# A change to a kernel

A Trainium2 kernel in raw Bass. Each change is traced through the code before it is run; then its result is given, and at the end why.

## The inputs

The reference program's inputs, by name, type and shape:

~~~text
x: float32 [8, 256, 288]
cond_1152: float32 [8, 288]
L0_cond_qkv_w: float32 [288, 864]
L0_cond_qkv_b: float32 [864]
L0_cond_proj_w: float32 [288, 288]
L0_cond_proj_b: float32 [288]
L0_cond_fc1_w: float32 [288, 1152]
L0_cond_fc1_b: float32 [1152]
L0_cond_fc2_w: float32 [1152, 288]
L0_cond_fc2_b: float32 [288]
L0_cond_ada_w: float32 [288, 1728]
L0_cond_ada_b: float32 [1728]
L1_cond_g1: float32 [1]
L1_cond_g2: float32 [1]
L1_cond_qkv_w: float32 [864, 288]
L1_cond_qkv_b: float32 [864]
L1_cond_qg: float32 [1]
L1_cond_kg: float32 [1]
L1_cond_proj_w: float32 [288, 288]
L1_cond_proj_b: float32 [288]
L1_cond_fc1_w: float32 [1152, 288]
L1_cond_fc1_b: float32 [1152]
L1_cond_fc2_w: float32 [288, 1152]
L1_cond_fc2_b: float32 [288]
L1_cond_ada_w: float32 [1728, 288]
L1_cond_ada_b: float32 [1728]
~~~

## The kernel

This version passes the check below. Parts that the changes do not touch are left out, as marked.

~~~python
from contextlib import ExitStack
import numpy as np
import concourse.bass as bass
from concourse import mybir
F32 = mybir.dt.float32
F32R = mybir.dt.float32r
U32 = mybir.dt.uint32
I32 = mybir.dt.int32
ALU = mybir.AluOpType
ACT = mybir.ActivationFunctionType
AX = mybir.AxisListType
P = 128
NB = 8
NU = 2 * NB
TOK = 256
NT = TOK // P
D = 288
H = 16
# ... lines 19 to 34 stand in the diff
EPS1 = 1e-12
EXP_SET, GELU_SETS = "exp_and_others", ("gelu_and_others", "gelu_apprx_tanh_and_others")
M0, M1, S0, S1, V0, V1, W0, W1 = range(8)
PASSES = ((0, 0, P), (1, 1, P), (0, 3, P), (1, 4, P), (3, 0, P), (4, 1, P), (2, 2, KREM))
COL_BLOCKS = ((0, BLK), (BLK, 2 * BLK), (2 * BLK, 3 * BLK), (3 * BLK, 4 * BLK), (4 * BLK, QKW))
def wait(eng, sem, value):
    if value > 0:
        eng.wait_ge(sem, value)
def is_unit(u):
    return 0 <= u < NU
def layer_of(u):
    return u // NB
def n_half(u):
# ... lines 48 to 53 stand in the diff
VAR_BASE = [sum(VAR_STEPS[:q]) for q in range(len(NORMS))]
def build(nc, A, out):
    with ExitStack() as ctx:
        sb = lambda name, shape, dt=F32: ctx.enter_context(nc.sbuf_tensor(name, shape, dt))
        sem = lambda name: ctx.enter_context(nc.semaphore(name))
# ... lines 59 to 75 stand in the diff
        xp = sb("xp", [P, NT, D])
        xr = sb("xr", [P, 2, NT, D])
        bn = sb("bn", [P, 2, NT, 6])
        mv = sb("mv", [P, 2, NT, 2])
        vtmp = sb("vtmp", [P, 2, NT])
        vtmp2 = sb("vtmp2", [P, 2, NT])
        rstd = sb("rstd", [P, 2, NT])
        z = sb("z", [P, NT, ZW])
# ... lines 84 to 87 left out
        res = sb("res", [P, NT, D])
        stack = sb("stack", [P, 2, 2, H // 2 * TOK], F32R)
        qk_h = sb("qk_h", [P, 5 * TOK], F32R)
        qk_l = sb("qk_l", [P, 5 * TOK], F32R)
        qk_row = sb("qk_row", [P, NT, QKW])
        sq = sb("sq", [P, QKW])
        ss = sb("ss", [P, NT, 2 * H])
        rs = sb("rs", [P, NT, 2 * H])
        rt = sb("rt", [P, NT, 2 * H])
        mx = sb("mx", [P, NT * H])
        nm = sb("nm", [2 * H, TOK], F32R)
        prob = sb("prob", [P, RING, 2 * TOK])
        v_sb = sb("v_sb", [P, 2, NT * H, 32])
        o_sb = sb("o_sb", [P, 4, TOK])
        rcp = sb("rcp", [P, NT, H])
        o_row = sb("o_row", [P, NT, ZW])
        with ExitStack() as at:
            sw = lambda name, shape, dt=F32R: at.enter_context(nc.sbuf_tensor(name, shape, dt))
            wqkv = sw("wqkv", [P, 5, 3 * D])
            wproj = sw("wproj", [P, 5, D])
            w1 = sw("w1", [P, 5, F])
            w2 = sw("w2", [P, 2, NM, D])
            g_hi = sw("g_hi", [P, NM, TOK])
            g_lo = sw("g_lo", [P, NM, TOK])
            g_y = sw("g_y", [P, 2, 3, TOK], F32)
        with ExitStack() as at:
            sw = lambda name, shape: at.enter_context(nc.sbuf_tensor(name, shape, F32))
            wqkv_raw = sw("wqkv_raw", [P, 5, 3 * D])
            wproj_raw = sw("wproj_raw", [P, 5, D])
            w1_raw = sw("w1_raw", [P, 5, F])
            w2_raw = sw("w2_raw", [P, 2, NM, D])
# ... lines 119 to 130 stand in the diff
        ps = ctx.enter_context(nc.psum_tensor("ps", [P, 8, 512], F32))
# ... lines 132 to 142 stand in the diff
        wt_done, wr_done = sem("wt_done"), sem("wr_done")
        xp_in, xr_in = sem("xp_in"), [sem("xr_in0"), sem("xr_in1")]
        gate_a_in, gate_m_in = sem("gate_a_in"), sem("gate_m_in")
        stack_in, nm_in, v_in = ([sem(f"{s}{p}") for p in range(2)] for s in ("stack_in", "nm_in", "v_in"))
        v_out, stored = sem("v_out"), sem("stored")
        bn_done, aggr_done, var_done, rstd_done = (sem(s) for s in ("bn_done", "aggr_done", "var_done", "rstd_done"))
        z_done, zt_ps, y_done, hi_done, rem_done, lo_done = (
            sem(s) for s in ("z_done", "zt_ps", "y_done", "hi_done", "rem_done", "lo_done"))
        qk_ps, qkr_ps, qkh_done, qkl_done = (sem(s) for s in ("qk_ps", "qkr_ps", "qkh_done", "qkl_done"))
        row_done, sq_done, ss_done, rs_chain, norm_done, ht_ps = (
            sem(s) for s in ("row_done", "sq_done", "ss_done", "rs_chain", "norm_done", "ht_ps"))
        v_ps, v_done = sem("v_ps"), sem("v_done")
        ordq_done, ordk_done, wide_done = sem("ordq_done"), sem("ordk_done"), sem("wide_done")
        mx_ps, mx_done, nt_ps, nm_done = (sem(s) for s in ("mx_ps", "mx_done", "nt_ps", "nm_done"))
        sc_ps, exp_done, av_ps, osb_done = (sem(s) for s in ("sc_ps", "exp_done", "av_ps", "osb_done"))
        ot_ps, rcp_done, orow_done, or_ps, ohi_done, olo_done = (
            sem(s) for s in ("ot_ps", "rcp_done", "orow_done", "or_ps", "ohi_done", "olo_done"))
        pj_ps, gated_done, x_att = (sem(s) for s in ("pj_ps", "gated_done", "x_att"))
        f1_ps, gelu_done, ghi_done, glo_done = (sem(s) for s in ("f1_ps", "gelu_done", "ghi_done", "glo_done"))
        f2_ps, f2g_done, x_mlp = (sem(s) for s in ("f2_ps", "f2g_done", "x_mlp"))
        def q_of(u, phase):
            return NORM_AT[("attention", "mlp")[phase], u]
        def stacked(u):
            if layer_of(u) == 0:
                return stack_in[0], 16 * STACK_DMAS * (u + 1)
            return stack_in[u % 2], 16 * STACK_DMAS * ((u - NB) // 2 + 1 + (NB if u % 2 == 0 else 0))
        block = ctx.enter_context(nc.Block())
# ... lines 170 to 181 stand in the diff
            def load_xp(u):
                b = u % NB
                if u > 0:
                    sp.wait_ge(z_done, 4 * q_of(u - 1, 0) + 4)
                for half in range(NT):
                    if layer_of(u) == 0:
                        src = A["x"][b, P * half:P * half + P, :].rearrange("(j r) d -> r j d", r=H)
                    else:
                        sp.wait_ge(stored, 16 * (b + 1))
                        src = x_mid[b, P * half:P * half + P, :]
                    sp.dma_start(xp[:, half, :], src).then_inc(xp_in, 16)
            def load_xr(u):
# ... lines 194 to 196 left out
                src = A["x"] if layer_of(u) == 0 else x_mid
                sp.dma_start(xr[:, u % 2, :, :], src[b].rearrange("(t p) d -> p t d", p=P)).then_inc(xr_in[u % 2], 16)
# ... lines 199 to 204 left out
            def store_x(u):
                to = x_mid if layer_of(u) == 0 else out
                sp.wait_ge(x_mlp, 2 * u + 2)
                sp.dma_start(to[u % NB].rearrange("(t p) d -> p t d", p=P), xr[:, u % 2, :, :]).then_inc(stored, 16)
            def store_gates(layer):
                sp.wait_ge(rows_set, 2 * layer + 2)
                wait(sp, tanh_done, layer)
                sp.dma_start(gates_dram[layer].rearrange("b g d -> b (g d)"), ada_rows[layer]).then_inc(gates_out, 16)
            def stack_rows(u, side):
# ... lines 214 to 219 left out
                sp.wait_ge(qkh_done, 3 * u + 1 + side)
                for half in range(2):
                    for part, tile in enumerate((qk_h, qk_h, qk_l) if side == 0 else (qk_h, qk_l, qk_h)):
                        if tile is qk_l:
                            sp.wait_ge(qkl_done, 3 * u + 1 + side)
                        rows = slice(64 * half + DH * part, 64 * half + DH * part + DH)
                        cols = tile[0:BLK, 2 * TOK * side:2 * TOK * (side + 1)]
                        if layer_of(u) == 0:
                            to = stack[rows, par, side, 0:14 * P].rearrange("d (h a t) -> d h a t", h=7, a=2)
                            src = cols.rearrange("r (a f t) -> r a f t", a=2, f=2)[:, :, half, :]
                        else:
                            to = stack[rows, par, side, 0:7 * TOK].rearrange("d (h t) -> d h t", h=7)
                            src = cols[:, half * TOK:(half + 1) * TOK]
                        sp.dma_start(to.bitcast(F32), src.bitcast(F32)).then_inc(stacked(u)[0], 16)
            def stack_tail(u):
# ... lines 235 to 237 left out
                for side in range(2):
                    for half in range(2):
                        for part, tile in enumerate((qk_h, qk_h, qk_l) if side == 0 else (qk_h, qk_l, qk_h)):
                            rows = slice(64 * half + DH * part, 64 * half + DH * part + DH)
                            if layer_of(u) == 0:
                                to = stack[rows, par, side, 14 * P:16 * P].rearrange("d (h t) -> d h t", h=2)
                                src = tile[2 * DH * side:2 * DH * (side + 1), 4 * TOK + half * P:4 * TOK + (half + 1) * P]
                            else:
                                to = stack[rows, par, side, 7 * TOK:8 * TOK]
                                src = tile[2 * DH * side + half:2 * DH * (side + 1):2, 4 * TOK:5 * TOK]
                            sp.dma_start(to.bitcast(F32), src.bitcast(F32)).then_inc(stacked(u)[0], 16)
            def max_rows(u):
                par = u % 2
                sp.wait_ge(nm_done, u + 1)
                for half in range(2):
                    if layer_of(u) == 0:
                        row, src = stack[64 * half + KMAX:64 * half + KSUM, 1, 0, :], nm[H * half:H * half + H, 0:P]
                    else:
                        row, src = stack[64 * half + KMAX:64 * half + KSUM, par, 0, :], nm[8 * half:8 * half + 8, :]
                    sp.dma_start(row.bitcast(F32), src.bitcast(F32)).then_inc(nm_in[par], 16)
            def clear_pattern(u):
# ... lines 259 to 262 left out
                for half in range(2):
                    sp.dma_start(stack[64 * half + KDATA:64 * half + KMAX, u % 2, 1, :].rearrange("p (h t) -> p h t", t=P).bitcast(F32),
                                 apart_r[:, 2, :].unsqueeze(1).to_broadcast([8, H, P]).bitcast(F32)).then_inc(zero_in, 16)
            def v_to_groups(u):
# ... lines 267 to 269 left out
                for half in range(2):
                    sp.dma_start(v_dram[par].rearrange("(j f r) d -> f r j d", f=2, r=H)[half], v_row[:, half, :]).then_inc(v_out, 16)
                sp.wait_ge(v_out, 32 * u + 32)
                wait(sp, av_ps, 4 * (u - 1))
# ... lines 274 to 288 stand in the diff
                    sp.dma_start(stack[64 * half + KDATA:64 * half + KMAX, 0, side, :].rearrange("p (h t) -> p h t", t=P).bitcast(F32),
                                 apart_r[:, side, :].unsqueeze(1).to_broadcast([8, H, P]).bitcast(F32)).then_inc(fill_in, 16)
                sp.dma_start(stack[64 * half + KMAX:64 * half + KSUM, 0, 1, :].rearrange("p (h t) -> p h t", t=P).bitcast(F32),
                             ones_r[0:1, :].unsqueeze(1).to_broadcast([1, H, P]).bitcast(F32)).then_inc(fill_in, 16)
            def step(n):
# ... lines 294 to 296 left out
                if is_unit(X) and layer_of(X) == 1:
                    if X - NB < 2:
                        clear_pattern(X)
                    stack_rows(X, 0)
                    stack_rows(X, 1)
# ... lines 302 to 312 stand in the diff
                    sp.wait_ge(f2_ps, 2 * NB)
                    load_w2(1)
                if is_unit(O):
                    load_gate_m(O)
# ... lines 317 to 322 left out
                if is_unit(S):
                    load_xr(S)
                if is_unit(R) and layer_of(R) == 0:
# ... lines 326 to 341 stand in the diff
                    store_gates(1)
                    sp.wait_ge(gates_out, 32)
            for n in range(-2, NU + 2):
# ... lines 345 to 347 left out
        def _(pool):
            def norm_scale(u, phase):
                q = q_of(u, phase)
                k = phase
                pool.wait_ge(aggr_done, 2 * q + 2)
                if layer_of(u) == 0:
                    pool.tensor_tensor(vtmp[:, k, :], mv[:, k, :, 1], floor[:, :], ALU.add).then_inc(var_done, 1)
                    pool.wait_ge(var_done, VAR_BASE[q] + 1)
                else:
                    pool.tensor_tensor(vtmp2[:, k, :], mv[:, k, :, 0], mv[:, k, :, 0], ALU.mult).then_inc(var_done, 1)
                    pool.wait_ge(var_done, VAR_BASE[q] + 1)
                    pool.tensor_tensor(vtmp2[:, k, :], vtmp2[:, k, :], mv[:, k, :, 1], ALU.add).then_inc(var_done, 1)
# ... lines 360 to 363 left out
            def h_lo(u, phase):
# ... lines 365 to 368 left out
            def add_attention(u, t):
# ... lines 370 to 372 left out
                pool.tensor_tensor(xr[:, u % 2, t, :], xr[:, u % 2, t, :], res[:, t, :], ALU.add).then_inc(x_att, 1)
            def add_mlp(u, t):
                pool.wait_ge(f2g_done, 2 * u + t + 1)
                pool.tensor_tensor(xr[:, u % 2, t, :], xr[:, u % 2, t, :], res[:, t, :], ALU.add).then_inc(x_mlp, 1)
# ... lines 377 to 380 left out
            def qk_norm(u, t):
# ... lines 382 to 384 left out
                scale = rs[:, t, 0:28].rearrange("p (b h) -> p b h", b=4)
                pool.tensor_tensor(main, main, scale.unsqueeze(2).to_broadcast([P, 4, DH, 7]), ALU.mult)
                rest = qk_row[:, t, 4 * BLK:QKW].rearrange("p (s d i) -> p s d i", s=2, d=DH)
                scale = rs[:, t, 28:32].rearrange("p (s i) -> p s i", s=2)
                pool.tensor_tensor(rest, rest, scale.unsqueeze(2).to_broadcast([P, 2, DH, 2]), ALU.mult).then_inc(norm_done, 1)
            def blocks_low(raw, w, layer, hi, lo):
                for blk in range(2):
                    pool.wait_ge(hi, 2 * layer + blk + 1)
# ... lines 393 to 398 left out
            def step(n):
# ... lines 400 to 431 left out
                if n == -2:
                    blocks_low(wproj_raw, wproj, 0, wp_hi, wp_lo)
                if n == -1:
                    blocks_low(w1_raw, w1, 0, w1_hi, w1_lo)
# ... lines 436 to 439 left out
            pool.memset(neg_half[:, :], -0.5).then_inc(pool_set, 1)
            pool.wait_ge(pool_set, 1)
            pool.memset(stack[:, 0, :, :].rearrange("p a t -> p (a t)").bitcast(F32), 0.0)
            pool.memset(v_sb[:, :, :, DH + 1:32].rearrange("p a t e -> p (a t) e"), 0.0)
            pool.memset(v_sb[:, :, :, DH:DH + 1].rearrange("p a t e -> p (a t) e"), 1.0).then_inc(set_up, 1)
            blocks_low(wqkv_raw, wqkv, 0, wq_hi, wq_lo)
            for n in range(-2, NU + 2):
# ... lines 447 to 454 stand in the diff
                    end = min(c + QKW, width)
                    wait(act, wr_done, tmp)
                    act.activation(sq[0:KREM, 0:end - c].bitcast(F32R), raw[0:KREM, 2, c:end], ACT.Copy).then_inc(wt_done, 1)
                    tmp += 1
            def w2_high(layer):
                act.wait_ge(w2_in, 48 * (layer + 1))
                for c in range(3):
                    m = slice(3 * c, 3 * c + 3)
                    act.activation(w2[:, 0, m, :], w2_raw[:, 1, m, :], ACT.Copy).then_inc(w2_hi, 1)
            def modulate(u, phase):
                q = q_of(u, phase)
                wait(act, rem_done, q)
                wait(act, lo_done, q)
                act.wait_ge(mod_set, (1 if phase == 0 else 2) if layer_of(u) == 0 else 3)
                for blk in range(3):
                    rows = P if blk < 2 else 3 * REM
                    act.wait_ge(zt_ps, 2 * q + (1 if blk < 2 else 2))
                    src = ps[0:rows, M0, blk * TOK:(blk + 1) * TOK] if blk < 2 else ps[0:rows, M1, 0:TOK]
                    b = u % NB
                    act.activation(y[0:rows, blk, :], src, ACT.Identity, bias=mod[0:rows, layer_of(u), 2 * phase, blk, b:b + 1],
                                   scale=mod[0:rows, layer_of(u), 2 * phase + 1, blk, b:b + 1]).then_inc(y_done, 1)
            def qk_high(u, part):
# ... lines 477 to 482 left out
                rows, cols = (BLK, 2 * TOK) if part < 2 else (4 * DH, TOK)
                bank = (S0, S1, S0)[part] if layer_of(u) == 0 else W1
                act.activation(qk_h[0:rows, 2 * TOK * part:2 * TOK * part + cols], ps[0:rows, bank, 0:cols], ACT.Copy,
                               scale=qk_gain[0:rows, layer_of(u), part:part + 1]).then_inc(qkh_done, 1)
# ... lines 487 to 500 left out
            def values_out(u, t):
# ... lines 502 to 505 left out
                else:
                    wait(act, av_ps, 4 * (u - 1))
                    act.activation(v_sb[:, u % 2, t * H:(t + 1) * H, 0:DH],
                                   ps[:, (V0, V1)[t], 0:D].rearrange("p (h d) -> p h d", h=H), ACT.Copy).then_inc(v_done, 1)
# ... lines 510 to 541 left out
            def negate_max(u):
                act.wait_ge(nt_ps, u + 1)
                wait(act, nm_in[(u - 1) % 2], 32 * ((u - 1) // 2 + 1) if u > 0 else 0)
                rows, cols = (2 * H, P) if layer_of(u) == 0 else (H, TOK)
                act.activation(nm[0:rows, 0:cols], ps[0:rows, M0, 0:cols], ACT.Copy, scale=-1.0).then_inc(nm_done, 1)
# ... lines 547 to 555 left out
            def step(n):
# ... lines 557 to 587 left out
                if is_unit(S):
                    o_copy(S, 1)
                chunk(6)
# ... lines 591 to 603 stand in the diff
                if is_unit(S):
                    o_copy(S, 2)
                if is_unit(X) and layer_of(X) == 0:
# ... lines 607 to 629 left out
                if is_unit(O):
                    g_high(O, 2)
                if G == 7:
# ... lines 633 to 648 stand in the diff
        def _(dve):
            def blocks_rest(raw, w, tmp, width):
                for c in range(0, width, QKW):
                    end = min(c + QKW, width)
                    tmp += 1
                    dve.wait_ge(wt_done, tmp)
                    dve.scalar_tensor_tensor(out=w[0:KREM, 2, c:end], in0=sq[0:KREM, 0:end - c], scalar=mask_w[0:KREM, 0:1],
                                             in1=raw[0:KREM, 2, c:end], op0=ALU.mult, op1=ALU.add).then_inc(wr_done, 1)
            def conditions(layer, part):
                dve.wait_ge(ada_ps, 1 if (layer, part) == (0, 0) else 3 * layer + 3)
# ... lines 659 to 691 stand in the diff
                    if phase == 0:
                        if t == 0:
                            dve.wait_ge(xp_in, 32 * (u + 1))
                        src = xp[:, t, :]
                    else:
                        dve.wait_ge(x_att, 2 * u + t + 1)
                        src = xr[:, u % 2, t, :]
                    dve.bn_stats(bn[:, phase, t, :], src).then_inc(bn_done, 1)
                for t in range(NT):
                    dve.wait_ge(bn_done, 2 * q + t + 1)
                    dve.bn_aggr(mv[:, phase, t, :], bn[:, phase, t, :]).then_inc(aggr_done, 1)
            def normalize(u, phase):
                q = q_of(u, phase)
                dve.wait_ge(rstd_done, q + 1)
                wait(dve, zt_ps, 2 * q)
                for t in range(NT):
                    src = xp[:, t, :] if phase == 0 else xr[:, u % 2, t, :]
                    rest = z[:, t, 2 * P:ZW].rearrange("p (a r) -> p a r", a=3)
                    wide = src[:, 2 * P:D].unsqueeze(1).to_broadcast([P, 3, REM])
                    for to, x_in in ((z[:, t, 0:2 * P], src[:, 0:2 * P]), (rest, wide)):
                        if layer_of(u) == 0:
                            ins = dve.tensor_scalar(to, x_in, mv[:, phase, t, 0:1], rstd[:, phase, t:t + 1],
                                                    ALU.subtract, ALU.mult)
# ... lines 715 to 717 left out
            def h_hi(u, phase):
# ... lines 719 to 724 left out
                dve.tensor_copy(hs[:, phase, 0:3, :], y[:, :, :]).then_inc(hi_done, 1)
# ... lines 726 to 729 left out
            def qk_low(u, part):
                dve.wait_ge(qkh_done, 3 * u + part + 1)
                rows, cols = (BLK, 2 * TOK) if part < 2 else (4 * DH, TOK)
                bank = (S0, S1, S0)[part] if layer_of(u) == 0 else W1
                at = slice(2 * TOK * part, 2 * TOK * part + cols)
                dve.scalar_tensor_tensor(out=qk_l[0:rows, at], in0=ps[0:rows, bank, 0:cols],
                                         scalar=qk_gain[0:rows, layer_of(u), part:part + 1], in1=qk_h[0:rows, at].bitcast(F32),
                                         op0=ALU.mult, op1=ALU.subtract).then_inc(qkl_done, 1)
# ... lines 738 to 768 left out
            def maxima(u, e):
# ... lines 770 to 772 left out
                src = ps[:, (M0, M1)[e % 2], :]
# ... lines 774 to 822 left out
            def step(n):
# ... lines 824 to 883 left out
                if n == -2:
                    blocks_rest(wproj_raw, wproj, 2, D)
                    conditions(0, 1)
                    gate_rows(0)
                if n == -1:
# ... lines 889 to 917 stand in the diff
            dve.scalar_tensor_tensor(out=b2[0:2, :, :].rearrange("p a d -> p (a d)"), in0=sq[0:2, 0:2 * D], scalar=mask_b[0:2, 0:1],
                                     in1=b2_raw, op0=ALU.mult, op1=ALU.add).then_inc(b2_chain, 1)
            for n in range(-2, NU + 2):
                step(n)
        @block.tensor
# ... lines 923 to 931 stand in the diff
                    phases = (1,)
                else:
                    phases = (0, 1) if part == 0 else ()
# ... lines 935 to 941 stand in the diff
                    for kind in range(2 * phase, 2 * phase + 2):
                        for blk in range(3):
# ... lines 944 to 950 stand in the diff
                if phases:
                    ins.then_inc(ada_ps, 1)
                if part == 1:
# ... lines 954 to 960 stand in the diff
            def transpose_z(u, phase):
                q = q_of(u, phase)
                pe.wait_ge(z_done, 4 * q + 4)
                wait(pe, y_done, 3 * q)
                for blk in range(2):
                    for t in range(NT):
                        ins = pe.transpose(ps[:, M0, blk * TOK + t * P:blk * TOK + (t + 1) * P],
                                           z[:, t, blk * P:(blk + 1) * P], ident[:, :])
                ins.then_inc(zt_ps, 1)
                for t in range(NT):
                    ins = pe.transpose(ps[0:3 * REM, M1, t * P:(t + 1) * P],
                                       z[:, t, 2 * P:ZW], ident[:, :])
                ins.then_inc(zt_ps, 1)
            def o_transpose(u):
                pe.wait_ge(osb_done, 4 * u + 4)
                pe.wait_ge(v_done, 2 * min(u + 3, NU))
                for t in range(NT):
                    for g in range(4):
                        ins = pe.transpose(ps[:, (V0, V1)[t], g * P:(g + 1) * P], o_sb[:, g, t * P:(t + 1) * P], ident[:, :])
# ... lines 980 to 998 left out
            def project(u, t):
# ... lines 1000 to 1004 left out
                rows_product((M0, M1)[t], 1, t, wproj, slice(0, D)).then_inc(pj_ps, 1)
            def qk_block(u, i):
                lo, hi = COL_BLOCKS[i]
                at = (S0, 0) if i in (0, 4) else (S0, TOK) if i == 1 else (S1, 0) if i == 2 else (S1, TOK)
                to = ps[0:hi - lo, at[0], at[1]:at[1] + TOK]
# ... lines 1010 to 1026 left out
            def heads_transpose(u, part):
# ... lines 1028 to 1034 left out
                for i in ((0, 1) if part < 2 else (0,)):
                    lo, hi = COL_BLOCKS[2 * part + i]
# ... lines 1037 to 1082 left out
            def scores(u, k):
                par = u % 2
                base = n_half(u)
                if k == 0:
                    pe.wait_ge(nm_in[par], 32 * (u // 2 + 1))
                    last = min(u + 1, NU - 1)
# ... lines 1089 to 1111 left out
            def prob_v(u, g):
# ... lines 1113 to 1123 left out
                if layer_of(u) == 0:
                    pe.wait_ge(exp_done, base + 2 * g + 2)
                    for half in range(2):
                        for c in range(4):
                            to = ps[32 * c:32 * c + 32, bank, at:at + TOK].rearrange("p (h f j) -> p f h j", f=2, j=8)[:, half, :, :]
# ... lines 1129 to 1171 left out
            def step(n):
# ... lines 1173 to 1258 left out
                if is_unit(X):
                    transpose_max(X)
                if n == -2:
                    condition(0, 1)
# ... lines 1263 to 1270 stand in the diff
def kernel(**inputs):
    import concourse.bacc as bacc
    from concourse.bass_utils import run_bass_kernel_spmd as run
    a = {k: np.asarray(v) for k, v in inputs.items()}
    f32 = np.float32
    def blocks(w):
        t = np.zeros((P, 3, w.shape[1]), f32)
        t[:, 0], t[:, 1] = w[0:P], w[P:2 * P]
# ... lines 1279 to 1334 stand in the diff
    build(nc, A, out)
    r = run(nc, [{f"in_{k}": v for k, v in ins.items()}], core_ids=[0])
    return r.results[0]["out"]
~~~

## The check

Each version is built for the chip and then run in the instruction-level simulator with its race detector on. The run must end, and the outputs must be finite and agree with the reference within bounds. A version can fail by a data race, a semaphore race, a deadlock, NaN or inf, wrong values, a read of memory that it has not written, or a refusal by the build. The simulator fills memory that was never written with NaN and refuses most reads of bytes that still belong to an earlier tile.

## Change 1, to the kernel above

~~~diff
--- before.py
+++ after.py
@@ -19,16 +19,22 @@
 DH = D // H
 F = 4 * D
 NM = F // P
+BH = 7
+GH, NG = 4, 4
+TG = 8
+NGT = TOK // TG
 REM = D - 2 * P
 ZW = 2 * P + 3 * REM
 KREM = 3 * REM + 2
-BLK = 7 * DH
+BLK = BH * DH
 QKW = 2 * D
 KDATA = 3 * DH
 KMAX = KDATA + 8
 KSUM = KMAX + 1
 RING = 8
-ADA = 6 * D
+ADA_KIND = 2 * P + 3 * REM
+ADA = 4 * ADA_KIND + 2 * D
+COND = 6 * D
 STACK_DMAS = 24
 BIG = 2.0 ** 100
 EPS0 = 1e-6
@@ -48,6 +54,14 @@
     return 8 * u if u <= NB else 8 * NB + 16 * (u - NB)
 def n_chunks(u):
     return 4 if layer_of(u) == 0 else 8
+def proj_rows():
+    rows = [(3, 0, 0, 0, 4, 0, DH), (3, 72, 1, 0, 3, 0, DH), (3, 126, 1, 3, 1, 0, 2),
+            (4, 0, 1, 3, 1, 2, 16), (4, 16, 2, 0, 4, 0, DH), (4, 88, 3, 0, 2, 0, DH), (4, 124, 3, 2, 1, 0, 4)]
+    for r in range(3):
+        rows += [(2, REM * r, 3, 2, 1, 4, 14), (2, REM * r + 14, 3, 3, 1, 0, DH)]
+    return rows
+PROJ_ROWS = proj_rows()
+WQ_DMAS, WP_DMAS, W_DMAS = 9, len(PROJ_ROWS) + 2, 3
 NORMS = [key for n in range(-2, NU + 2) for key in (("attention", n + 2), ("mlp", n - 1)) if is_unit(key[1])]
 NORM_AT = {key: q for q, key in enumerate(NORMS)}
 VAR_STEPS = [1 if layer_of(u) == 0 else 3 for _, u in NORMS]
@@ -59,17 +73,16 @@
         ident = sb("ident", [P, P])
         mask_w = sb("mask_w", [P, 1])
         mask_b = sb("mask_b", [P, 1])
-        gains = sb("gains", [P, 7])
+        gains = sb("gains", [P, 4])
+        of_q = sb("of_q", [P, 1])
+        of_k = sb("of_k", [P, 1])
         qk_gain = sb("qk_gain", [P, 2, 3])
         neg_half = sb("neg_half", [P, NT])
         floor = sb("floor", [P, NT])
-        pad = sb("pad", [P, NT])
-        ada_bt = sb("ada_bt", [P, 2, 4, 3])
         mod = sb("mod", [P, 2, 4, 3, NB])
         c_t = sb("c_t", [P, 3, NB])
         c_e = sb("c_e", [P, 3, NB])
         s_c = sb("s_c", [P, 3, NB])
-        apart = sb("apart", [8, 2, P])
         apart_r = sb("apart_r", [8, 3, P], F32R)
         ones_r = sb("ones_r", [P, P], F32R)
         b2 = sb("b2", [P, 2, D], F32R)
@@ -119,12 +132,12 @@
         with ExitStack() as at:
             sw = lambda name, shape: at.enter_context(nc.sbuf_tensor(name, shape, F32))
             sw("ada_gap", [P, 5 * (3 * D + D + F)])
-            ada_w1 = sw("ada_w1", [P, 3, ADA])
-            ada_w0 = sw("ada_w0", [P, 3, ADA])
-            ada_brow = sw("ada_brow", [P, QKW])
+            ada_w1 = sw("ada_w1", [P, 3, COND])
+            ada_w0 = sw("ada_w0", [P, 3, COND])
+            apart = sw("apart", [TG, 2, TOK])
         ada_w = (ada_w0, ada_w1)
         ada_rows = (o_row[0:NB, :, :].rearrange("p a d -> p (a d)")[:, 0:2 * D], res[0:NB, :, :].rearrange("p a d -> p (a d)"))
-        mod_chain, pool_set = sem("mod_chain"), sem("pool_set")
+        pool_set = sem("pool_set")
         b2_raw = o_sb[0:2, :, :].rearrange("p a t -> p (a t)")[:, 0:2 * D]
         b2_hi = sq[0:2, 0:2 * D].bitcast(F32R)
         v_row = qk_row[:, :, 0:D]
@@ -132,11 +145,12 @@
         x_mid = nc.dram_tensor("x_mid", (NB, TOK, D), F32, kind="Internal").ap()
         v_dram = nc.dram_tensor("v_scratch", (2, TOK, D), F32, kind="Internal").ap()
         gates_dram = nc.dram_tensor("gates_scratch", (2, NB, 2, D), F32, kind="Internal").ap()
-        const_in, c_in, bias_in, gain_set, c_chain = (sem(s) for s in ("const_in", "c_in", "bias_in", "gain_set", "c_chain"))
+        const_in, c_in, bias_in, gain_chain, c_chain = (
+            sem(s) for s in ("const_in", "c_in", "bias_in", "gain_chain", "c_chain"))
         set_up, b2_chain, fill_in, zero_in = (sem(s) for s in ("set_up", "b2_chain", "fill_in", "zero_in"))
         ada_in = [[sem(f"ada_in{l}{p}") for p in range(2)] for l in range(2)]
-        brow_in, ada_ps, mod_set, rows_set, tanh_done, gates_out = (
-            sem(s) for s in ("brow_in", "ada_ps", "mod_set", "rows_set", "tanh_done", "gates_out"))
+        ada_ps, mod_set, rows_set, tanh_done, gates_out = (
+            sem(s) for s in ("ada_ps", "mod_set", "rows_set", "tanh_done", "gates_out"))
         wq_in, wp_in, w1_in, w2_in = (sem(s) for s in ("wq_in", "wp_in", "w1_in", "w2_in"))
         wq_hi, wp_hi, w1_hi, w2_hi = (sem(s) for s in ("wq_hi", "wp_hi", "w1_hi", "w2_hi"))
         wq_lo, wp_lo, w1_lo, w2_lo = (sem(s) for s in ("wq_lo", "wp_lo", "w1_lo", "w2_lo"))
@@ -170,12 +184,33 @@
         @block.sync
         def _(sp):
             def load_ada(layer, part):
-                cols = slice(0, 2 * D) if part == 0 else slice(2 * D, ADA)
-                sp.dma_start(ada_w[layer][:, :, cols], A[f"ada_w{layer}"][:, :, cols]).then_inc(ada_in[layer][part], 16)
-            def load_blocks(raw, name, layer, w_in):
-                w = A[f"{name}{layer}"]
+                to, w, b, done = ada_w[layer], A[f"ada_w{layer}"], A[f"ada_b{layer}"], ada_in[layer][part]
+                kinds = slice(2 * part, 2 * part + 2)
+                by_kind = lambda ap: ap.rearrange("p (k c) -> p k c", k=4)[:, kinds, 0:D]
+                for i in range(3):
+                    sp.dma_start(by_kind(to[:, i, 0:4 * D]), by_kind(w[:, i, 0:4 * ADA_KIND])).then_inc(done, 16)
+                sp.dma_start(by_kind(to[REM:REM + 1, 2, 0:4 * D]), by_kind(b[0:1, 0:4 * ADA_KIND])).then_inc(done, 16)
+                if part == 1:
+                    sp.dma_start(to[:, :, 4 * D:COND], w[:, :, 4 * ADA_KIND:ADA]).then_inc(done, 16)
+                    sp.dma_start(to[REM:REM + 1, 2, 4 * D:COND], b[0:1, 4 * ADA_KIND:ADA]).then_inc(done, 16)
+            def load_w1(layer):
                 for blk, slot in ((0, 3), (1, 4), (2, 2)):
-                    sp.dma_start(raw[:, slot, :], w[:, blk, :]).then_inc(w_in, 16)
+                    sp.dma_start(w1_raw[:, slot, :], A[f"w1{layer}"][:, blk, :]).then_inc(w1_in, 16)
+            def load_wqkv(layer):
+                for blk, slot in ((0, 3), (1, 4), (2, 2)):
+                    to, w = wqkv_raw[:, slot, :], A[f"wqkv{layer}"][:, blk, :]
+                    sides = w[:, 0:QKW].rearrange("p (s c) -> p s c", s=2)
+                    sp.dma_start(to[:, 0:4 * BLK].rearrange("p (s c) -> p s c", s=2), sides[:, :, 0:2 * BLK]).then_inc(wq_in, 16)
+                    sp.dma_start(to[:, 4 * BLK:QKW].rearrange("p (s c) -> p s c", s=2), sides[:, :, 2 * BLK:D]).then_inc(wq_in, 16)
+                    sp.dma_start(to[:, QKW:3 * D], w[:, QKW:3 * D]).then_inc(wq_in, 16)
+            def load_wproj(layer):
+                w = A[f"wproj{layer}"]
+                heads = w.rearrange("(j e) g n -> g j e n", j=GH)
+                for slot, row, g, j, nj, d, nd in PROJ_ROWS:
+                    src = heads[g, j:j + nj, d:d + nd, :] if nj > 1 else heads[g, j, d:d + nd, :]
+                    sp.dma_start(wproj_raw[row:row + nj * nd, slot, :], src).then_inc(wp_in, 16)
+                for row in (3 * REM, 3 * REM + 1):
+                    sp.dma_start(wproj_raw[row:row + 1, 2, :], w[DH:DH + 1, 0, :]).then_inc(wp_in, 16)
             def load_w2(layer):
                 for c in range(3):
                     sp.dma_start(w2_raw[:, 1, 3 * c:3 * c + 3, :], A[f"w2{layer}"][:, 3 * c:3 * c + 3, :]).then_inc(w2_in, 16)
@@ -274,15 +309,14 @@
                 sp.dma_start(v_sb[:, par, :, 0:DH],
                              v_dram[par].rearrange("(j g) (h d) -> h j g d", j=8, h=H)).then_inc(v_in[par], 16)
             sp.dma_start(c_t[:, :, :], A["c_t"]).then_inc(c_in, 16)
-            for tile, name in ((ident, "ident"), (mask_w, "mask_w"), (mask_b, "mask_b"), (gains, "gains"), (apart, "apart"),
-                               (ada_bt, "ada_bt")):
+            for tile, name in ((ident, "ident"), (mask_w, "mask_w"), (gains, "gains"), (apart, "apart")):
                 sp.dma_start(tile[...], A[name]).then_inc(const_in, 16)
             load_xp(0)
             load_ada(0, 0)
-            load_blocks(wqkv_raw, "wqkv", 0, wq_in)
-            sp.dma_start(b2_raw, A["b2"]).then_inc(bias_in, 16)
+            load_wqkv(0)
+            for layer in range(2):
+                sp.dma_start(b2_raw[:, layer * D:(layer + 1) * D], A[f"b2{layer}"][0:2, :]).then_inc(bias_in, 16)
             load_ada(0, 1)
-            sp.dma_start(ada_brow[0:NB, :], A["ada_brow"][0]).then_inc(brow_in, 16)
             sp.wait_ge(set_up, 3)
             for half in range(2):
                 for side in range(2):
@@ -302,11 +336,11 @@
                     stack_tail(X)
                 if O == 7:
                     sp.wait_ge(pj_ps, 2 * NB)
-                    load_blocks(wproj_raw, "wproj", 1, wp_in)
+                    load_wproj(1)
                 if is_unit(R + 1):
                     load_xp(R + 1)
                 if n == -2:
-                    load_blocks(wproj_raw, "wproj", 0, wp_in)
+                    load_wproj(0)
                 if is_unit(S):
                     load_gate_a(S)
                 if G == 7:
@@ -326,16 +360,15 @@
                     v_to_groups(R)
                 if R == 7:
                     sp.wait_ge(v_ps, 2 * NB)
-                    load_blocks(wqkv_raw, "wqkv", 1, wq_in)
+                    load_wqkv(1)
                 if O == 7:
                     sp.wait_ge(f1_ps, NM * NB)
-                    load_blocks(w1_raw, "w1", 1, w1_in)
+                    load_w1(1)
                 if n == -2:
                     load_ada(1, 0)
                     load_ada(1, 1)
-                    load_blocks(w1_raw, "w1", 0, w1_in)
+                    load_w1(0)
                     store_gates(0)
-                    sp.dma_start(ada_brow[0:NB, :], A["ada_brow"][1]).then_inc(brow_in, 16)
                 if n == -1:
                     sp.wait_ge(ada_ps, 6)
                     load_w2(0)
@@ -447,8 +480,8 @@
                 step(n)
         @block.scalar
         def _(act):
-            def blocks_high(raw, w, layer, w_in, hi, tmp, width):
-                act.wait_ge(w_in, 48 * (layer + 1))
+            def blocks_high(raw, w, layer, w_in, dmas, hi, tmp, width):
+                act.wait_ge(w_in, 16 * dmas * (layer + 1))
                 for blk in range(2):
                     act.activation(w[:, blk, :], raw[:, 3 + blk, :], ACT.Copy).then_inc(hi, 1)
                 for c in range(0, width, QKW):
@@ -591,13 +624,13 @@
                 if is_unit(O):
                     modulate(O, 1)
                 if R == 8:
-                    blocks_high(wqkv_raw, wqkv, 1, wq_in, wq_hi, 5, 3 * D)
+                    blocks_high(wqkv_raw, wqkv, 1, wq_in, WQ_DMAS, wq_hi, 5, 3 * D)
                 if O == 7:
                     act.wait_ge(ss_done, 2 * (R - NB))
-                    blocks_high(wproj_raw, wproj, 1, wp_in, wp_hi, 7, D)
+                    blocks_high(wproj_raw, wproj, 1, wp_in, WP_DMAS, wp_hi, 7, D)
                 if O == 8:
                     act.wait_ge(ss_done, 2 * (R - NB))
-                    blocks_high(w1_raw, w1, 1, w1_in, w1_hi, 8, F)
+                    blocks_high(w1_raw, w1, 1, w1_in, W_DMAS, w1_hi, 8, F)
                 chunk(7)
                 if is_unit(X) and layer_of(X) == 0:
                     order_q(X, 0)
@@ -633,16 +666,16 @@
                     w2_high(1)
                 if n == -2:
                     act.wait_ge(b2_chain, 2)
-                    blocks_high(wproj_raw, wproj, 0, wp_in, wp_hi, 2, D)
+                    blocks_high(wproj_raw, wproj, 0, wp_in, WP_DMAS, wp_hi, 2, D)
                 if n == -1:
-                    blocks_high(w1_raw, w1, 0, w1_in, w1_hi, 3, F)
+                    blocks_high(w1_raw, w1, 0, w1_in, W_DMAS, w1_hi, 3, F)
                     act.wait_ge(rows_set, 4)
                     act.activation(ada_rows[1], ada_rows[1], ACT.Tanh).then_inc(tanh_done, 1)
                 if n == 0:
                     w2_high(0)
             act.wait_ge(c_in, 16)
             act.activation(c_e[:, :, :], c_t[:, :, :], ACT.Exp, scale=-1.0).then_inc(c_chain, 1)
-            blocks_high(wqkv_raw, wqkv, 0, wq_in, wq_hi, 0, 3 * D)
+            blocks_high(wqkv_raw, wqkv, 0, wq_in, WQ_DMAS, wq_hi, 0, 3 * D)
             for n in range(-2, NU + 2):
                 step(n)
         @block.vector
@@ -659,33 +692,26 @@
                 for phase in ((0,) if layer == 0 and part == 0 else (1,) if layer == 0 else (0, 1)):
                     if layer == 1 and part == 1:
                         break
-                    kinds = slice(2 * phase, 2 * phase + 2)
                     src = ps[:, W0, 6 * NB * phase:6 * NB * (phase + 1)].rearrange("p (k c b) -> p k c b", k=2, c=3)
-                    dve.tensor_tensor(mod[:, layer, kinds, 0:2, :], src[:, :, 0:2, :],
-                                      ada_bt[:, layer, kinds, 0:2].unsqueeze(3).to_broadcast([P, 2, 2, NB]),
-                                      ALU.add).then_inc(mod_chain, 1)
+                    shift, scale = mod[:, layer, 2 * phase, :, :], mod[:, layer, 2 * phase + 1, :, :]
+                    dve.tensor_copy(shift[:, 0:2, :], src[:, 0, 0:2, :])
                     for r in range(3):
-                        dve.tensor_tensor(mod[REM * r:REM * r + REM, layer, kinds, 2, :], src[0:REM, :, 2, :],
-                                          ada_bt[0:REM, layer, kinds, 2].unsqueeze(2).to_broadcast([REM, 2, NB]),
-                                          ALU.add).then_inc(mod_chain, 1)
-                    count[0] += 4
-                    dve.wait_ge(mod_chain, count[0])
-                    for blks in (slice(0, 2), slice(2, 3)):
-                        rows = P if blks.start == 0 else 3 * REM
-                        scale = mod[0:rows, layer, 2 * phase + 1, blks, :]
+                        rows = slice(REM * r, REM * r + REM)
+                        dve.tensor_copy(shift[rows, 2, :], src[0:REM, 0, 2, :])
+                    for rows, of, blks in [(slice(0, P), slice(0, P), slice(0, 2))] + [
+                            (slice(REM * r, REM * r + REM), slice(0, REM), slice(2, 3)) for r in range(3)]:
                         if layer == 0:
-                            last = dve.tensor_scalar(scale, scale, 1.0, None, ALU.add)
+                            last = dve.tensor_scalar(scale[rows, blks, :], src[of, 1, blks, :], 1.0, None, ALU.add)
                         else:
-                            last = dve.tensor_scalar(scale, scale, 1.0, gains[0:rows, phase:phase + 1], ALU.add, ALU.mult)
+                            last = dve.tensor_scalar(scale[rows, blks, :], src[of, 1, blks, :], 1.0, gains[of, phase:phase + 1],
+                                                     ALU.add, ALU.mult)
                 if not (layer == 1 and part == 1):
                     last.then_inc(mod_set, 1)
             def gate_rows(layer):
-                dve.wait_ge(brow_in, 16 * (layer + 1))
                 dve.wait_ge(ada_ps, 3 * layer + 3)
                 for i in range(2):
                     src = ps[0:NB, W0, 96:96 + D] if i == 0 else ps[0:NB, W1, 0:D]
-                    dve.tensor_tensor(ada_rows[layer][:, i * D:(i + 1) * D], src, ada_brow[0:NB, i * D:(i + 1) * D],
-                                      ALU.add).then_inc(rows_set, 1)
+                    dve.tensor_copy(ada_rows[layer][:, i * D:(i + 1) * D], src).then_inc(rows_set, 1)
             def stats(u, phase):
                 q = q_of(u, phase)
                 for t in range(NT):
@@ -889,29 +915,40 @@
                     conditions(1, 0)
                     gate_rows(1)
                     blocks_rest(w1_raw, w1, 3, F)
-            count = [0]
             dve.memset(y[:, 2, :], 1.0)
             dve.memset(hs[:, 1, 2, :].bitcast(F32), 1.0)
             dve.memset(ones_r[:, :].bitcast(F32), 1.0)
             dve.memset(b2[:, :, :].bitcast(F32), 0.0).then_inc(set_up, 1)
             dve.memset(qk_gain[:, 0, 0:1], float(DH) ** -0.5)
             dve.memset(qk_gain[:, 0, 1:2], 1.0)
-            dve.wait_ge(const_in, 16 * 6)
-            dve.tensor_copy(apart_r[:, 0:2, :], apart[:, :, :])
-            dve.tensor_scalar(apart_r[:, 2, :], apart[:, 0, :], 0.0, None, ALU.mult).then_inc(set_up, 1)
-            dve.tensor_copy(qk_gain[:, 0, 2:3], gains[:, 5:6])
+            dve.wait_ge(const_in, 16 * 4)
+            for side in range(2):
+                dve.tensor_copy(apart_r[:, side, :].rearrange("p (r j) -> p r j", j=TG),
+                                apart[:, side, :].rearrange("p (j g) -> p g j", j=TG)[:, 0:H, :])
+            dve.tensor_scalar(apart_r[:, 2, :], apart[:, 0, 0:P], 0.0, None, ALU.mult).then_inc(set_up, 1)
+            dve.tensor_scalar(mask_b[:, :], ident[:, 1:2], -1.0, None, ALU.mult)
+            dve.tensor_reduce(of_q[:, :], ident[:, 0:2 * DH], AX.X, ALU.add).then_inc(gain_chain, 1)
             dve.tensor_copy(qk_gain[:, 1, 0:1], gains[:, 2:3])
-            dve.tensor_scalar(qk_gain[:, 1, 1:2], gains[:, 3:4], float(DH) ** 0.5, None, ALU.mult)
-            dve.tensor_tensor(qk_gain[:, 1, 2:3], gains[:, 4:5], gains[:, 6:7], ALU.mult).then_inc(gain_set, 1)
+            dve.tensor_scalar(qk_gain[:, 1, 1:2], gains[:, 3:4], float(DH) ** 0.5, None, ALU.mult).then_inc(gain_chain, 1)
+            dve.wait_ge(gain_chain, 2)
+            dve.tensor_scalar(of_k[:, :], of_q[:, :], -1.0, 1.0, ALU.mult, ALU.add).then_inc(gain_chain, 1)
+            dve.wait_ge(gain_chain, 3)
+            for layer in range(2):
+                dve.tensor_scalar(qk_gain[:, layer, 2:3], of_q[:, :], qk_gain[:, layer, 0:1], None, ALU.mult).then_inc(gain_chain, 1)
+                dve.wait_ge(gain_chain, 4 + 2 * layer)
+                dve.scalar_tensor_tensor(out=qk_gain[:, layer, 2:3], in0=of_k[:, :], scalar=qk_gain[:, layer, 1:2],
+                                         in1=qk_gain[:, layer, 2:3], op0=ALU.mult, op1=ALU.add).then_inc(gain_chain, 1)
             dve.wait_ge(c_chain, 1)
             dve.tensor_scalar(c_e[:, :, :], c_e[:, :, :], 1.0, None, ALU.add).then_inc(c_chain, 1)
             dve.wait_ge(c_chain, 2)
             dve.reciprocal(c_e[:, :, :], c_e[:, :, :]).then_inc(c_chain, 1)
             dve.wait_ge(c_chain, 3)
             dve.tensor_tensor(s_c[:, :, :], c_e[:, :, :], c_t[:, :, :], ALU.mult).then_inc(c_chain, 1)
+            dve.wait_ge(c_chain, 4)
+            dve.memset(s_c[REM:REM + 1, 2, :], 1.0).then_inc(c_chain, 1)
             conditions(0, 0)
             blocks_rest(wqkv_raw, wqkv, 0, 3 * D)
-            dve.wait_ge(bias_in, 16)
+            dve.wait_ge(bias_in, 32)
             dve.wait_ge(wr_done, 2)
             dve.tensor_copy(b2_hi, b2_raw).then_inc(b2_chain, 1)
             dve.wait_ge(b2_chain, 1)
@@ -923,9 +960,8 @@
         def _(pe):
             def condition(layer, part):
                 w = ada_w[layer]
-                pe.wait_ge(c_chain, 4)
-                for p in range(part + 1):
-                    pe.wait_ge(ada_in[layer][p], 16)
+                pe.wait_ge(c_chain, 5)
+                pe.wait_ge(ada_in[layer][part], 16 * (4, 6)[part])
                 if layer == 0 and part == 0:
                     phases = (0,)
                 elif layer == 0:
@@ -935,7 +971,7 @@
                 if layer == 0 and part == 1:
                     pe.wait_ge(mod_set, 1)
                 if layer == 1 and part == 0:
-                    pe.wait_ge(ada_in[1][1], 16)
+                    pe.wait_ge(ada_in[1][1], 16 * 6)
                     pe.wait_ge(mod_set, 2)
                     pe.wait_ge(rows_set, 2)
                 for phase in phases:
@@ -944,7 +980,7 @@
                             at = 6 * NB * phase + ((kind % 2) * 3 + blk) * NB
                             c = kind * D + blk * P
                             for i in range(3):
-                                rows = P if i < 2 else REM
+                                rows = P if i < 2 else REM + 1
                                 m = P if blk < 2 else REM
                                 ins = pe.matmul(ps[0:m, W0, at:at + NB], w[0:rows, i, c:c + m], s_c[0:rows, i, :],
                                                 start=(i == 0), stop=(i == 2))
@@ -954,7 +990,7 @@
                     for g in range(2):
                         to = ps[0:NB, W0, 96:96 + D] if g == 0 else ps[0:NB, W1, 0:D]
                         for i in range(3):
-                            rows = P if i < 2 else REM
+                            rows = P if i < 2 else REM + 1
                             ins = pe.matmul(to, s_c[0:rows, i, :], w[0:rows, i, (4 + g) * D:(5 + g) * D],
                                             start=(i == 0), stop=(i == 2))
                     ins.then_inc(ada_ps, 1 if layer == 0 else 2)
@@ -1263,8 +1299,8 @@
                 if n == -1:
                     condition(1, 0)
                     condition(1, 1)
-            pe.wait_ge(const_in, 16 * 6)
-            pe.wait_ge(gain_set, 1)
+            pe.wait_ge(const_in, 16 * 4)
+            pe.wait_ge(gain_chain, 7)
             condition(0, 0)
             for n in range(-2, NU + 2):
                 step(n)
@@ -1279,56 +1315,46 @@
         for r in range(3):
             t[REM * r:REM * (r + 1), 2] = w[2 * P:]
         return t
-    def with_bias(w, b):
-        t = blocks(w)
-        t[3 * REM:KREM, 2] = b
-        return t
-    heads = (range(0, 14, 2), range(1, 14, 2), range(14, 16))
-    order = [[h * DH + d for d in range(DH) for h in blk] for blk in heads]
-    cols = np.array(order[0] + order[1] + [D + o for o in order[0] + order[1]] + order[2] + [D + o for o in order[2]]
-                    + list(range(2 * D, 3 * D)))
+    order = [h * DH + d for blk in (range(0, 2 * BH, 2), range(1, 2 * BH, 2), range(2 * BH, H)) for d in range(DH) for h in blk]
+    cols = np.array(order + [D + o for o in order] + list(range(2 * D, 3 * D)))
     kinds = (0, 1, 3, 4)
-    ada_cols = np.array([j for kind in kinds + (2, 5) for j in range(kind * D, (kind + 1) * D)])
+    ada_cols = [j for kind in kinds for j in list(range(kind * D, (kind + 1) * D)) + list(range(kind * D + 2 * P, (kind + 1) * D)) * 2]
+    ada_cols = np.array(ada_cols + list(range(2 * D, 3 * D)) + list(range(5 * D, 6 * D)))
     ins = {"x": np.ascontiguousarray(a["x"])}
-    ada_bt = np.zeros((P, 2, 4, 3), f32)
     for layer in range(2):
         g = lambda name: a[f"L{layer}_cond_{name}"]
         turn = (lambda w: w) if layer == 0 else (lambda w: w.T)
-        ins[f"wqkv{layer}"] = with_bias(turn(g("qkv_w"))[:, cols], g("qkv_b")[cols])
-        ins[f"wproj{layer}"] = with_bias(turn(g("proj_w")), g("proj_b"))
-        ins[f"w1{layer}"] = with_bias(turn(g("fc1_w")), g("fc1_b"))
+        wqkv = blocks(turn(g("qkv_w"))[:, cols])
+        wqkv[3 * REM:KREM, 2] = g("qkv_b")[cols]
+        w1 = blocks(turn(g("fc1_w")))
+        w1[3 * REM:KREM, 2] = g("fc1_b")
+        wproj = np.zeros((P, NG, D), f32)
+        pw = turn(g("proj_w")).reshape(NG, GH, DH, D)
+        for j in range(GH):
+            wproj[32 * j:32 * j + DH] = pw[:, j].transpose(1, 0, 2)
+        wproj[DH, 0] = g("proj_b")
+        ins[f"wqkv{layer}"], ins[f"w1{layer}"], ins[f"wproj{layer}"] = wqkv, w1, wproj
         ins[f"w2{layer}"] = np.ascontiguousarray(turn(g("fc2_w")).reshape(NM, P, D).transpose(1, 0, 2))
+        ins[f"b2{layer}"] = np.ascontiguousarray(np.broadcast_to(g("fc2_b"), (P, D)))
         ada = np.zeros((P, 3, ADA), f32)
         aw = turn(g("ada_w"))[:, ada_cols]
         ada[:, 0], ada[:, 1], ada[0:REM, 2] = aw[0:P], aw[P:2 * P], aw[2 * P:]
         ins[f"ada_w{layer}"] = ada
-        for i, kind in enumerate(kinds):
-            b = g("ada_b")[kind * D:(kind + 1) * D]
-            ada_bt[:, layer, i, 0], ada_bt[:, layer, i, 1] = b[0:P], b[P:2 * P]
-            ada_bt[0:3 * REM, layer, i, 2] = np.tile(b[2 * P:], 3)
-    ins["ada_bt"] = ada_bt
-    ins["ada_brow"] = np.ascontiguousarray(np.stack(
-        [np.broadcast_to(a[f"L{layer}_cond_ada_b"][ada_cols[4 * D:]], (NB, 2 * D)) for layer in range(2)]))
-    b2 = np.concatenate([a[f"L{layer}_cond_fc2_b"] for layer in range(2)])
-    ins["b2"] = np.ascontiguousarray(np.broadcast_to(b2, (2, 2 * D)))
+        ins[f"ada_b{layer}"] = np.ascontiguousarray(np.broadcast_to(g("ada_b")[ada_cols], (NB, ADA)))
     c_t = np.zeros((P, 3, NB), f32)
     ct = a["cond_1152"].T
     c_t[:, 0], c_t[:, 1], c_t[0:REM, 2] = ct[0:P], ct[P:2 * P], ct[2 * P:]
     ins["c_t"] = c_t
-    own = np.arange(8)[:, None] == np.arange(P)[None, :] % 8
-    ins["apart"] = np.ascontiguousarray(np.stack([own.astype(f32), np.where(own, 0.0, -BIG).astype(f32)], axis=1))
+    own = (np.arange(TG)[:, None] == np.arange(TOK)[None, :] // NGT)
+    ins["apart"] = np.ascontiguousarray(np.broadcast_to(
+        np.stack([own.astype(f32), np.where(own, 0.0, -BIG).astype(f32)], axis=1), (TG, 2, TOK)))
     ins["ident"] = np.eye(P, dtype=f32)
     rows = np.arange(P)
+    ins["sumsel"] = (rows[:, None] == 32 * (rows[None, :] // 32) + DH).astype(f32)
+    ins["mask_x"] = -((rows >= 2 * REM) & (rows < 3 * REM)).astype(f32)[:, None]
     ins["mask_w"] = -(((rows >= REM) & (rows < 2 * REM)) | (rows == KREM - 1)).astype(f32)[:, None]
-    ins["mask_b"] = -(rows == 1).astype(f32)[:, None]
-    of_q = rows < 2 * DH
-    gains = np.zeros((P, 7), f32)
-    for i, k in enumerate(("g1", "g2", "qg", "kg")):
-        gains[:, i] = a[f"L1_cond_{k}"]
-    gains[:, 4] = np.where(of_q, gains[:, 2], gains[:, 3])
-    gains[:, 5] = np.where(of_q, float(DH) ** -0.5, 1.0)
-    gains[:, 6] = np.where(of_q, 1.0, float(DH) ** 0.5)
-    ins["gains"] = gains
+    ins["gains"] = np.ascontiguousarray(np.broadcast_to(
+        np.concatenate([a[f"L1_cond_{k}"] for k in ("g1", "g2", "qg", "kg")]), (P, 4)))
     nc = bacc.Bacc("TRN2", target_bir_lowering=False, num_devices=1)
     A = {k: nc.dram_tensor(f"in_{k}", v.shape, F32, kind="ExternalInput").ap() for k, v in ins.items()}
     out = nc.dram_tensor("out", (NB, TOK, D), F32, kind="ExternalOutput").ap()
~~~

### Trace

1. The diff, hunk by hunk.
   - Constants: ADA_KIND = 256 + 96 = 352, ADA = 4·352 + 576 = 1984, COND = 1728. `PROJ_ROWS` and the DMA counts are new.
   - Tiles: `gains` shrinks to [P, 4], `of_q` and `of_k` are added, `pad` and `ada_bt` go. `apart` becomes [8, 2, 256] in the overlaid region where `ada_brow` lay.
   - Semaphores: `gain_set` becomes `gain_chain`; `mod_chain` and `brow_in` go.
   - SP: `load_ada` becomes four or six DMAs with a bias row. `load_wqkv` (9 DMAs), `load_wproj` (15) and `load_w1` (3) replace `load_blocks`. b2 takes two DMAs.
   - ACT: `blocks_high` takes a DMA count.
   - DVE: `conditions` and `gate_rows` copy without adding a bias; setup derives `mask_b` and `qk_gain` and sets one row of `s_c` to 1.
   - PE: contraction of REM + 1 = 33 rows, new wait values.
   - Host: new packed layouts.

2. Does `proj_rows` tile the rows? Slot 3 holds 72 rows, then 54 at 72, then 2 at 126: 128. Slot 4 holds 16, 72 at 16, 36 at 88, 4 at 124: 128. Slot 2, for r = 0, 1, 2, holds 14 + 18 = 32 rows from 32r, so 0..95. Rows 96 and 97 take `w[DH:DH + 1, 0, :]`, which the host fills by `wproj[DH, 0] = g("proj_b")`. The destinations are disjoint, and the printed consumers read slot 2 only in `0:KREM`, 98 rows. The count is 7 + 6 + 2 = 15 and ACT waits for 240·(layer + 1). The `[4, 18, 288]` source into 72 partitions has the same form as `load_xp`, whose `r j d` source goes into a two-dimensional tile. This hunk is sound.

3. Do the wqkv columns keep their places? The host packs q as 252 + 36 columns, then k the same, then v. The first DMA takes columns 0:252 of each side into 0:504, the second takes 252:288 of each into 504:576, the third takes v. That is the former order, and 3·3 = 9 DMAs match `WQ_DMAS`. The destinations are disjoint.

4. `load_ada(0, 0)`, first trip. `to` is `ada_w0`, `kinds` is 0:2. For i = 0, 1, 2, `by_kind(to[:, i, 0:4 * D])` is [128, 2, 288], with source `[P, 4, 352][:, 0:2, 0:288]`. Shapes agree. At i = 2 the destination is all 128 partitions of slot 2, row 32 included; the host leaves that row zero, since only `ada[0:REM, 2]` is set.
   The next line is `sp.dma_start(by_kind(to[REM:REM + 1, 2, 0:4 * D]), by_kind(b[0:1, 0:4 * ADA_KIND])).then_inc(done, 16)`. It writes partition 32, slot 2, kinds 0 and 1: exactly bytes that the third DMA also writes.

5. What orders those two writes? Between them SP has no `wait_ge`; both only increment `done`. The Trainium skill's page on DMA says that two DMAs, even through the same engine and queue, are not ordered in their writes, and that the ordering available is the first one's completion semaphore. Issue order on SP therefore closes nothing. The engines need not coincide either: a 128-partition transfer sprays over 16 engines, while the bias DMA's slowest non-unit dimension is 2 (kinds), so it uses at most two engines. If the zeros land last, the bias of those kinds is lost. The consumer's `pe.wait_ge(ada_in[layer][part], 16 * (4, 6)[part])` waits for all four and so cannot decide which landed last. This is an unordered write after write to SBUF.

6. Part 1 repeats it twice. The i = 2 DMA and its bias row overlap in kinds 2:4. Then `to[:, :, 4 * D:COND]` covers partition 32 of slot 2, followed at once by `to[REM:REM + 1, 2, 4 * D:COND]`. `load_ada(1, 0)` and `load_ada(1, 1)` repeat the pattern in `ada_w1`. None has a wait between.

7. Does the old code have the overlap? No: the bias came in separate tiles, `ada_bt` and `ada_brow`, and each part was a single DMA. The new line creates the pair.

8. Is the ones row of `s_c` ordered? `tensor_tensor` brings `c_chain` to 4, DVE waits for 4, `memset(s_c[REM:REM + 1, 2, :], 1.0)` brings 5, and PE waits for 5. Partition 32 is a quadrant start. Row 32 times the weight row adds the bias, provided that row holds it.

9. `conditions`: the copies and scale writes read PSUM bank W0 after the `ada_ps` wait, and the last instruction increments `mod_set`. DVE is a FIFO engine, so earlier copies are complete by then. `gains[of, ...]` is a [rows, 1] pointer scalar starting at partition 0, and each instruction has one tensor input, from PSUM. Layer 0 takes the plain + 1.0. The removed `mod_chain` waits guarded an in-place update that no longer exists.

10. Gains: the reduce gives `gain_chain` 1, the layer 1 scale 2, `of_k` 3, layer 0 gives 4 and 5, layer 1 gives 6 and 7. The waits 2, 3, 4 and 6 precede the dependent reads, and PE waits for 7. `of_q` sums `ident[:, 0:36]`, 1 for rows under 36. Layer 1 column 2 is qg for q rows and kg·√18 for k rows, as before. `mask_b` is minus column 1 of the identity, written before the `gain_chain` waits and read long after them.

11. `apart`: host value 1 where g = column // 32. The view `(j g) -> g j` with `[:, 0:H, :]` gives column 32j + r, so `apart_r` at 8r + j is own(j), the former `% 8` pattern. It occupies 2048 bytes where `ada_brow` took 2304, at offset 41472 past the gap, which lies inside `g_y`. DVE reads it in setup after `const_in` reaches 64 (four DMAs); `g_y` serves the MLP stage of units, much later. The exact `g_y` lines are left out.

12. b2: two DMAs to disjoint column halves, wait 32. This agrees.

13. Weighing. Steps 4 to 6 give a pair of DMAs that write partition 32 of `ada_w` slot 2 with no wait between, at the very start of SP's stream and on every schedule. Lost bias values would be only a possible consequence, and in a run that happens to land them in issue order the numbers would be right; the unordered pair itself is there regardless. The remaining doubt is whether the detector treats one issuing queue as ordered, which the DMA page contradicts. The forecast is a data race on the bias row of `ada_w0`.

Verdict before the run: it fails with a data race (chance of passing: 15 in 100).

### Result

The version failed with a data race.

~~~text
RaceCondition: Single-core race (core 0)
WRITE(ada_w0) without proper synchronization with prior op WRITE(ada_w0) that updates ada_in00 to 48, but this WRITE only waited on ada_in00 >= 0. Both are SDMA packets (numbered per (queue, engine) ring, over the whole run, in the order their producers registered them): prior is packets on HWDGE queue of SP (qSPDynamicHW) engines 0,1,2,3,4,5,6,7,8,9,10,11,12,13,14,15 (#9 on engine 0); current is packets on HWDGE queue of SP (qSPDynamicHW) engines 0,1 (#10 on engine 0): the two DMAs spray these bytes over their engines differently (or the simulator does not know which engine moves which byte o [cut]
Prior Instruction I-61 :  SP DMACopy out=[dt.float32@ada_w0_set+3456:[[5184, 128], [288, 2], [1, 288]]] in=[dt.float32@in_ada_w0_set+3968:[[5952, 128], [352, 2], [1, 288]]] queue=qSPDynamicHW mode=Copy oob_is_err=True cce_op=AluOpType.bypass single_packet=False ant_dge_precooked=True  update:S[ada_in00]+=16
Current Instruction I-62 :  SP DMACopy out=[dt.float32@ada_w0_set+169344:[[5184, 1], [288, 2], [1, 288]]] in=[dt.float32@in_ada_b0_set:[[352, 2], [1, 1], [1, 288]]] queue=qSPDynamicHW mode=Copy oob_is_err=True cce_op=AluOpType.bypass single_packet=False ant_dge_precooked=False  update:S[ada_in00]+=16
~~~

## Trying a fix

Steps 4 and 5 found it: I-61 is the slot 2 load, whose increment brings `ada_in00` to 48, and I-62 is the bias row on `ada_w0` partition 32, waiting for 0. The repair must make both pairs disjoint, since only `REM` rows carry weights. The message is cut.

~~~diff
--- before.py
+++ after.py
@@ -188,9 +188,10 @@
                 kinds = slice(2 * part, 2 * part + 2)
                 by_kind = lambda ap: ap.rearrange("p (k c) -> p k c", k=4)[:, kinds, 0:D]
-                for i in range(3):
-                    sp.dma_start(by_kind(to[:, i, 0:4 * D]), by_kind(w[:, i, 0:4 * ADA_KIND])).then_inc(done, 16)
+                for i, rows in ((0, P), (1, P), (2, REM)):
+                    sp.dma_start(by_kind(to[0:rows, i, 0:4 * D]), by_kind(w[0:rows, i, 0:4 * ADA_KIND])).then_inc(done, 16)
                 sp.dma_start(by_kind(to[REM:REM + 1, 2, 0:4 * D]), by_kind(b[0:1, 0:4 * ADA_KIND])).then_inc(done, 16)
                 if part == 1:
-                    sp.dma_start(to[:, :, 4 * D:COND], w[:, :, 4 * ADA_KIND:ADA]).then_inc(done, 16)
+                    sp.dma_start(to[:, 0:2, 4 * D:COND], w[:, 0:2, 4 * ADA_KIND:ADA]).then_inc(done, 16)
+                    sp.dma_start(to[0:REM, 2, 4 * D:COND], w[0:REM, 2, 4 * ADA_KIND:ADA]).then_inc(done, 16)
                     sp.dma_start(to[REM:REM + 1, 2, 4 * D:COND], b[0:1, 4 * ADA_KIND:ADA]).then_inc(done, 16)
             def load_w1(layer):
@@ -962,5 +963,5 @@
                 w = ada_w[layer]
                 pe.wait_ge(c_chain, 5)
-                pe.wait_ge(ada_in[layer][part], 16 * (4, 6)[part])
+                pe.wait_ge(ada_in[layer][part], 16 * (4, 7)[part])
                 if layer == 0 and part == 0:
                     phases = (0,)
@@ -972,5 +973,5 @@
                     pe.wait_ge(mod_set, 1)
                 if layer == 1 and part == 0:
-                    pe.wait_ge(ada_in[1][1], 16 * 6)
+                    pe.wait_ge(ada_in[1][1], 16 * 7)
                     pe.wait_ge(mod_set, 2)
                     pe.wait_ge(rows_set, 2)
~~~

Weights now fill rows 0:32 of slot 2 and the bias fills row 32, so no two loads name the same bytes, in either part or layer. Part 1 issues seven DMAs, 3 + 1 + 2 + 1, and both PE waits ask for 112. Rows 33 and up stay unwritten, but the printed matmuls read only `REM + 1` rows there. What remains is a fault behind the first one, perhaps in the new `wproj` loads or the overlaid `apart`. Chance of passing: 84 in 100.

The patched version passed the check.

The pass confirms that disjoint rows remove the reported pair and that the new counts agree; the patched version was not run on a chip. It cures the fault without adding a wait, for one more DMA in each part 1, and keeps the packed layouts and bias row. "The repair must make both pairs disjoint" is too strict: an SP wait for the padded load's completion count, before the bias row is issued, would also order the two writes. No run tested the part 1 split alone.

## Why change 1 failed

The deciding rule is on the DMA page of the Trainium skill: two DMAs from one queue do not order their writes; the first one's completion semaphore does. By that page a chip could be harmed: host zeros landing last would erase the bias. Before the change each part was loaded by one DMA and the bias lay in `ada_bt` and `ada_brow`, so no second write met the padding.

The trace in hindsight. Steps 4 and 5 decided it, and both hold. The result settles the doubt in step 13 whether the detector counts one issuing queue as ordered: it does not for this pair. Step 5's bound of two engines matches the message. Step 6's further pairs in part 1 and `ada_w1` are not in the message, which reports one pair; the patched version removes them too. Step 11 left the `g_y` timing on left-out lines, as it said; the same overlay stands in the patched version, which passed.

To carry over. When a change puts a bias row into a padded tile by a second DMA, check whether the main load already covers that row's padding; two DMAs that write the same bytes, from one queue or from two, are not ordered by their issue; a wait for the first one's full completion count before the second is issued orders them, and a split that leaves them no byte in common removes the need.
